# A change to a kernel

A Trainium2 kernel in raw Bass. Each change is traced through the code before it is run; then its result is given, and at the end why.

## The inputs

From the reference program:

~~~python
kernel_name = 'mk_flamingo_gated_d1_seqx_r8_d10e80'
~~~

The reference program's inputs, by name, type and shape:

~~~text
x: float32 [32, 64, 512]
ctx_4096: float32 [32, 64, 512]
g_xattn: float32 [1]
g_ffn: float32 [1]
L0_xattn_Wq: float32 [512, 4096]
L0_xattn_Wk: float32 [512, 1024]
L0_xattn_Wv: float32 [512, 1024]
L0_xattn_Wo: float32 [4096, 512]
L0_xattn_q_norm_w: float32 [128]
L0_xattn_k_norm_w: float32 [128]
L0_ffn_gate_w: float32 [513, 3]
L0_ffn_gate_b: float32 [3]
L0_ffn_w1: float32 [3, 512, 512]
L0_ffn_b1: float32 [3, 512]
L0_ffn_w2: float32 [3, 512, 512]
L0_ffn_b2: float32 [3, 512]
~~~

## The kernel

This version passes the check below. Parts that the changes do not touch are left out, as marked.

~~~python
import concourse.bass as bass
from concourse import mybir
from contextlib import ExitStack
B, S, D = 32, 64, 512
HEADS, KVH, HD = 32, 8, 128
GRP = HEADS // KVH
NE = 3
P = 128
CH = D // P
NB = P // S
CELLS = 4
QUARTERS = B // (NB * CELLS)
ITS = KVH // 2
NIT = QUARTERS * ITS
GATED = (QUARTERS - 1) * ITS
UNITS = 2 * CELLS
NUNIT = NIT * UNITS
PIECE = 512
RING = 4
Q0, Q1, KV, O0, O1, SLOTS = 0, 4, 8, 12, 16, 20
FIRST = 8
FIRST_LO = FIRST // 2
TURNS = 20
LATE = 12
# ... lines 25 to 38 left out
def flamingo_block(nc, x, ctx_cols, g_xattn, g_ffn, wq, wk, wv, wo, qnw, knw, gate_w, gate_b, w1, b1, w2, b2, consts, x2_dram, p_dram, q_dram, out):
# ... lines 40 to 49 left out
    w2_v = w2.rearrange("e (c p) n -> p (e c) n", p=P)
    b_rows = out.rearrange("b s d -> (b s) d")
    es = ExitStack()
    with es:
# ... lines 54 to 61 left out
        raw = sb("raw", [P, RING, PIECE])
# ... lines 63 to 65 left out
        first_xn = [rows5[:, (4 - c) * D:(5 - c) * D] for c in range(CELLS)]
# ... lines 67 to 111 left out
        h = raw[:, :, :]
# ... lines 113 to 158 left out
        after = sb("after", [P, 3 * 4 * PIECE])
# ... lines 160 to 171 left out
        v_bank, q_bank = ps_kv0, ps_q[:, :]
# ... lines 173 to 176 left out
        ld = [sem(f"raw_in{i}") for i in range(RING)]
# ... lines 178 to 180 left out
        w_hi_set, w_lo_set = sem("w_hi_set"), sem("w_lo_set")
        xrow_in, crow_in = sem("xrow_in"), sem("crow_in")
        st_a, st_b, st_c, ln_pow, xn_set = (sem(n) for n in ("ln_stats", "ln_moments", "ln_eps", "ln_rstd", "xn_set"))
        lat_t, lat_hi, lat_lo, ctx_hi, ctx_lo = (sem(n) for n in ("lat_transposed", "lat_hi_set", "lat_lo_set", "ctx_hi_set", "ctx_lo_set"))
# ... lines 185 to 190 left out
        vhi_set, vlo_set, kT_set = (sem(n) for n in ("v_hi_set", "v_lo_set", "kT_set"))
# ... lines 192 to 202 left out
        f_w_hi, f_w_lo = sem("f_w_hi"), sem("f_w_lo")
        xt_in = [sem(f"tile_rows_in{k}") for k in range(XBUF)]
        t_hx, t_hturn, t_hhi, t_hlo, t_up, t_b1, t_act, t_sum, t_turn, t_ahi, t_alo, t_down, t_b2, t_y, t_out = (sem(n) for n in (
            "tile_h_set", "tile_h_turned", "tile_hT_hi", "tile_hT_lo", "up_done", "b1_added", "act_set", "act_summed", "act_turned",
            "aT_hi_set", "aT_lo_set", "down_done", "b2_added", "expert_added", "tile_out"))
        def wait(eng, s, value):
            if not isinstance(value, int) or value > 0:
                eng.wait_ge(s, value)
        def since(it, s, back):
            return not isinstance(it, int) or it * UNITS + s >= back
# ... lines 213 to 219 stand in the diff
            return range((s * 5 + 1) // 2, (s * 5 + 6) // 2)
        def v_cell(it, s):
            if is_last(it):
                return (0, 1, 2, None, 3, None, None, None)[s]
            return s if s < CELLS else None
        def is_last(it):
            return isinstance(it, int) and it == NIT - 1
        def k_ahead(it, s):
            return s - CELLS if s >= CELLS and not is_last(it) else None
        def k_turn(it, s):
            if isinstance(it, int) and it == 0 and 1 <= s <= CELLS:
                return s - 1, s - 1, k_bank(True, s - 1)
            if s > CELLS and not is_last(it):
                return it * CELLS + (s - 1), s - 5, k_bank(False, s - 5)
            if s == 0 and not (isinstance(it, int) and it == 0):
                return it * CELLS + 3, 3, k_bank(False, 3)
            return None
        def k_taken(it, s):
            if isinstance(it, int) and it == 0 and 1 <= s <= CELLS:
                return k_turn(it, s)
            if s > CELLS + 1 and not is_last(it):
                return it * CELLS + (s - 2), s - 6, k_bank(False, s - 6)
            if s < 2 and not (isinstance(it, int) and it == 0):
                return it * CELLS + 2 + s, 2 + s, k_bank(False, 2 + s)
            return None
        def k_new(it, s):
            if isinstance(it, int) and it == 0 and s < CELLS:
# ... lines 247 to 250 left out
        def piece_home(t, it, j):
            last = isinstance(it, int) and it == NIT - 1
# ... lines 253 to 262 left out
            if j < 6:
                if isinstance(it, int) and it == 0:
# ... lines 265 to 273 left out
        def k_weights(t, it, s, c):
            if isinstance(it, int) and it == 0 and s >= CELLS:
# ... lines 276 to 284 left out
        def split_kv(it, j):
            return not is_last(it) and j in (4, 5, 14, 15)
        def first_home(t, n):
            return t[:, n * PIECE:(n + 1) * PIECE] if n < 4 else kv_home(t, n - 4)
        def first_raw(n):
            return raw[:, n, :] if n < 4 else first_kv[n - 4].rearrange("p (c n) -> p c n", c=2)
        def raw_piece(it, j):
            v = raw[:, j % RING, :]
# ... lines 293 to 297 left out
        def kvt_cell(t, par, cell):
            if isinstance(cell, int):
# ... lines 300 to 313 left out
        first_bank = (ps_tq, ps_s, ps_o, ps_o)
        def first_cols(cell, src):
            return by_chunk(first_bank[cell][:, :] if src else y[:, CELLS + cell, :], src)
# ... lines 317 to 325 left out
        def iterations(eng, body, ahead=0):
# ... lines 327 to 332 left out
            with eng.Fori(GATED, NIT - 2) as it:
                body(it, QUARTERS - 1)
            body(NIT - 2, QUARTERS - 1)
            body(NIT - 1, QUARTERS - 1)
        def gated(it, q):
            if q in (1, 2):
                return ((it - ITS, it - q * ITS),)
            if q == QUARTERS - 1 and not isinstance(it, int):
# ... lines 341 to 346 left out
        N = NUNIT
        block = es.enter_context(nc.Block())
        @block.sync
        def _(sp):
            def cols(t, c, n, first):
                return t[:, c, first:first + n] if isinstance(first, int) else t[:, c, bass.ds(first, n)]
            def load_piece(it, j):
                n = FIRST + it * TURNS + j
                gp, coming = ((it + k) % ITS if isinstance(it, int) else sp.snap((it + k) % ITS) for k in range(2))
                if not isinstance(it, int) or n >= FIRST + RING:
                    sp.wait_ge(w_lo_set, n - RING + 1 - FIRST_LO)
                else:
                    sp.wait_ge(first_lo if n % 2 else w_lo_set, n % RING // 2 + 1)
                dst = raw[:, j % RING, :]
                last = isinstance(it, int) and it == NIT - 1
                if j < 4:
                    src = cols(wq_v, j, PIECE, gp * (2 * PIECE) + PIECE)
                elif last and j < 8:
                    src = out_rows(gp * (2 * GRP) + j - 4)
                elif last and j < 16:
                    src = w1_v[:, j - 8, :]
                elif last:
                    src = out_rows(gp * (2 * GRP) + GRP + j - 16) if j < 20 else w1_v[:, 2 * CH + j - 20, :]
                elif split_kv(it, j):
                    src = kv_src(j - 4 if j < 6 else j - 12, coming)
                    dst = dst.rearrange("p (c n) -> p c n", c=2)
                elif j < 10:
                    src = out_rows(gp * (2 * GRP) + j - 6)
                elif j < 14:
                    src = cols(wq_v, j - 10, PIECE, coming * (2 * PIECE))
                else:
                    src = out_rows(gp * (2 * GRP) + GRP + j - 16)
                sp.dma_start(dst, src).then_inc(ld[j % RING], 16)
            def out_rows(r):
                return wo_v[:, r, :] if isinstance(r, int) else wo_v[:, bass.ds(r, 1), :].rearrange("p a n -> p (a n)")
            def kv_src(j, gp):
                c = slice(j % 2 * 2, j % 2 * 2 + 2)
                t = (wk_v, wv_v)[j // 2]
                return t[:, c, gp * 256:gp * 256 + 256] if isinstance(gp, int) else t[:, c, bass.ds(gp * 256, 256)]
            def row(t, cell):
                return t[:, cell, :] if isinstance(cell, int) else t[:, bass.ds(sp.snap(cell), 1), :].rearrange("p a d -> p (a d)")
            def load_x(it):
                p = it + CELLS
                sp.wait_ge(xn_set, p)
                sp.wait_ge(ctx_lo, p)
                sp.dma_start(xrow, row(x_rows, p)).then_inc(xrow_in, 16)
            def load_ctx(it):
                p = it + CELLS
                sp.wait_ge(xn_set, p + 1)
                sp.dma_start(xrow, row(c_cols, p)).then_inc(crow_in, 16)
            def load_y(q, c):
                sp.wait_ge(x2_out, 16 * (q - 1))
                sp.wait_ge(g_kept, 1 + CELLS * (q - 1))
                if q == 1:
                    sp.wait_ge(ctx_lo, c + 1)
                sp.dma_start(y[:, q % 2 * CELLS + c, :], x_rows[:, q * CELLS + c, :]).then_inc(y_next, 16)
            def store_y(q):
                sp.wait_ge(y_added, (q + 1) * (UNITS * ITS))
# ... lines 405 to 409 left out
                sp.wait_ge(p_out, turned * 16)
                sp.wait_ge(pTlo_set, turned)
                for j in range(4):
                    src = p_dram[half].rearrange("(i k) (j x) -> j k i x", i=4, j=4)
                    sp.dma_start(pT[j * 32:(j + 1) * 32, :].rearrange("k (i x) -> k i x", i=4), src[j]).then_inc(p_in, 16)
            def get_q(turned, half):
                sp.wait_ge(q_out, turned * 16)
                sp.wait_ge(s_done, turned)
# ... lines 418 to 423 stand in the diff
                    get_q(turned, (s + 1) % 2)
                coming = [(it, j) for j in pieces_of(it, s + 1)] if s < UNITS - 1 else [(it + 1, j) for j in pieces_of(it + 1, 0)]
                if isinstance(it, int) and it == 0 and s == 0:
# ... lines 427 to 437 stand in the diff
            def iteration_loads(it, ctx=True, x=True, y_of=None):
                for s in range(UNITS):
                    unit_loads(it, s)
                    if ctx and s == 2:
                        load_ctx(it)
                    if y_of is not None and s < CELLS:
                        load_y(y_of, s)
                    if x and s == CELLS:
                        load_x(it + 1)
# ... lines 447 to 463 left out
            for c in range(CH):
                sp.dma_start(raw[:, c, :], wq_v[:, c, 0:PIECE]).then_inc(ld[c], 16)
            for j in range(CH):
                sp.dma_start(first_raw(4 + j), kv_src(j, 0)).then_inc(kv_in[j], 16)
            sp.dma_start(y[:, CELLS + 1, :], c_cols[:, 1, :]).then_inc(c_in[1], 16)
            for c in range(2, CELLS):
                sp.dma_start(y[:, c, :], x_rows[:, c, :]).then_inc(x_in[c], 16)
                sp.dma_start(y[:, CELLS + c, :], c_cols[:, c, :]).then_inc(c_in[c], 16)
            for j in range(4):
# ... lines 473 to 489 stand in the diff
            store_y(0)
            with sp.Fori(ITS + 1, 2 * ITS) as it:
                iteration_loads(it)
            iteration_loads(2 * ITS, y_of=2)
            store_y(1)
            with sp.Fori(2 * ITS + 1, GATED - 1) as it:
                iteration_loads(it)
            iteration_loads(GATED - 1, x=False)
# ... lines 498 to 500 left out
            for s in range(UNITS):
                unit_loads(NIT - 2, s)
                if s == 0:
                    sp.wait_ge(g_kept, 1 + n12)
                    sp.wait_ge(ctx_lo, NIT)
                    sp.dma_start(masks, consts[:, P:4 * P]).then_inc(s_masks, 16)
                if s == 1:
                    sp.wait_ge(w_sum, 1)
                    sp.dma_start(b1_sb, b1.rearrange("e d -> (e d)").partition_broadcast(P)).then_inc(b1_in, 16)
                if s == 6:
# ... lines 511 to 537 stand in the diff
            sp.dma_start(b2_sb, b2.rearrange("e d -> (e d)").partition_broadcast(P)).then_inc(b2_in, 16)
            sp.dma_start(gw_late, gate_w[0:D, :].rearrange("d e -> (d e)").partition_broadcast(P)).then_inc(gw_in2, 16)
            sp.wait_ge(y_added, NUNIT)
            sp.dma_start(x2_rows[:, n12:n12 + CELLS, 0:D], y_last).then_inc(x2_out, 16)
            for t in range(NT):
                store_tile(t)
                if t + XBUF == TILES[0]:
                    sp.wait_ge(r_gate, 2)
                    sp.dma_start(x2_rows[:, n12:n12 + CELLS, D:ROW], stat[:, 0:CELLS, :]).then_inc(stat_out, 16)
# ... lines 547 to 555 left out
        def _(pool):
            pow_ = lambda out, a, n: nc.gpsimd.tensor_tensor(out, a, half[:, 0:n], ALU.pow)
            def low_piece(it, j):
                n = FIRST + it * TURNS + j
                pool.wait_ge(w_hi_set, n + 1)
                nc.gpsimd.tensor_tensor(piece_home(w_lo, it, j), raw_piece(it, j), as_fp32(piece_home(w_hi, it, j)),
                                        ALU.subtract).then_inc(w_lo_set, 1)
            def first_low(n):
                pool.wait_ge(w_hi_set, n + 1)
                nc.gpsimd.tensor_tensor(first_home(w_lo, n), first_raw(n), as_fp32(first_home(w_hi, n)),
                                        ALU.subtract).then_inc(w_lo_set, 1)
# ... lines 567 to 581 left out
            def iteration(it, q):
                for s in range(UNITS):
                    i = it * UNITS + s
                    start = isinstance(it, int) and it == 0
# ... lines 586 to 618 left out
            for n in range(0, FIRST, 2):
                first_low(n)
            ln_power(1)
            iterations(pool, iteration)
            for k in range(LATE):
                pool.wait_ge(f_w_hi, k + 1)
                nc.gpsimd.tensor_tensor(late_home(False, k), raw[:, k % RING, :], as_fp32(late_home(True, k)),
                                        ALU.subtract).then_inc(f_w_lo, 1)
# ... lines 627 to 629 left out
        def _(act_e):
            def high_piece(it, j):
                if isinstance(it, int) and it == 0 and j == 18:
                    act_e.wait_ge(k_done, 2 * CELLS)
                act_e.wait_ge(ld[j % RING], 16 * ((FIRST + it * TURNS) // 4 + j // 4) if isinstance(it, int) else
                              it * (4 * TURNS) + 16 * (FIRST // 4 + j // 4))
                nc.scalar.activation(piece_home(w_hi, it, j), raw_piece(it, j), ACT.Copy).then_inc(w_hi_set, 1)
            def first_high(n):
                act_e.wait_ge(ld[n] if n < 4 else kv_in[n - 4], 16)
                nc.scalar.activation(first_home(w_hi, n), first_raw(n), ACT.Copy).then_inc(w_hi_set, 1)
            def q_part(i, bank):
                act_e.wait_ge(q_done, i + 1)
                wait(act_e, q_out, 16 * i)
                for g in range(GRP):
                    last = nc.scalar.activation(q_blocks[:, g * HD:(g + 1) * HD], bank[:, g * HD:(g + 1) * HD], ACT.Square,
                                                accum_out=ssq[:, 0, g:g + 1])
                last.then_inc(q_sq, 1)
# ... lines 647 to 650 left out
            def o_high(m):
                act_e.wait_ge(o_done, m + 1)
                nc.scalar.activation(oT_hi[:, :, :, :], ps_o[:, :].rearrange("p (b g s) -> p g b s", b=NB, g=GRP),
                                     ACT.Copy).then_inc(oThi_set, 1)
            def put_q(i, half):
                act_e.wait_ge(q_turn, i + 1)
                act_e.dma_start(q_dram[half], q_blocks).then_inc(q_out, 16)
# ... lines 658 to 667 left out
            def softmax(m):
                act_e.wait_ge(max_set, m + 1)
                wait(act_e, p_turn, m)
                for r in range(GRP):
                    last = nc.scalar.activation(prob[:, r, :], ps_s[:, r * HD:(r + 1) * HD], ACT.Exp,
                                                bias=nmax[:, r:r + 1], accum_out=rsum[:, r:r + 1])
                last.then_inc(exp_set, 1)
            def first_turned(cell, src):
                hi_set = (ctx_hi, lat_hi)[src]
                if src:
                    act_e.wait_ge(lat_t, cell + 1)
                else:
                    act_e.wait_ge(c_in[cell], 16)
                nc.scalar.activation(prep_dst(kvt_hi, 0, cell, src), first_cols(cell, src), ACT.Copy).then_inc(hi_set, 1)
# ... lines 682 to 685 left out
                nc.scalar.activation(xn, row, ACT.Abs, scale=gate_rstd[:, j:j + 1], bias=gate_shift[:, j:j + 1],
                                     accum_out=asum[:, bass.ds(act_e.snap(k), 1)]).then_inc(g_abs, 1)
            def iteration(it, q):
                start = isinstance(it, int) and it == 0
                for s in range(UNITS):
                    i = it * UNITS + s
                    pieces, k = list(pieces_of(it, s)), k_new(it, s)
                    if not start:
# ... lines 694 to 706 stand in the diff
                        router_exp(0)
                    for j in pieces:
                        high_piece(it, j)
                    for j, (cell_no, cell) in enumerate(gated(it, q)):
                        if s == strength_unit(q, j):
                            at = act_e.snap(cell + (q - 1) % 2 * CELLS)
                            gate_strength(it - ITS, cell_no, j, y[:, bass.ds(at, 1), :].rearrange("p a d -> p (a d)"))
                    if k and not (start and s):
                        k_part(k[0], k[2])
                    if v_cell(it, s) is not None:
                        v_part(it, v_cell(it, s))
                    if k and start and s:
# ... lines 719 to 738 stand in the diff
                    row = act_e.value_load(slot_t[0][0:1, NB * t + b:NB * t + b + 1], min_val=0, max_val=B - 1)
                    act_e.dma_start(xt[t][b * half:(b + 1) * half, :], x2_dram[bass.ds(row * S, S), :]).then_inc(xt_in[t], 16)
            def late_high(k):
                act_e.wait_ge(ld[k % RING], 16 * ((FIRST + NIT * TURNS + 4) // 4 + k // RING))
                nc.scalar.activation(late_home(True, k), raw[:, k % RING, :], ACT.Copy).then_inc(f_w_hi, 1)
            def router_exp(k):
                act_e.wait_ge(r_lgt, k + 1)
                nc.scalar.activation(homes[k]["r3"][2], homes[k]["r3"][1], ACT.Exp).then_inc(r_exp, 1)
# ... lines 747 to 777 left out
            first_turned(0, 1)
            first_high(2)
            first_high(3)
            first_turned(0, 0)
            act_e.wait_ge(s_par, 64)
            nc.scalar.activation(small[:, 2:4], small[:, 0:2], ACT.Tanh).then_inc(s_tanh, 1)
            for n in range(4, FIRST):
                first_high(n)
# ... lines 786 to 814 stand in the diff
            for n in range(4, STEPS + 1):
                if n % 2 and (n + 1) // 2 < NT:
                    h_high((n + 1) // 2)
                a_high(n - 1)
                if n < STEPS:
                    functions(n)
                if 6 <= n < 6 + CELLS:
                    late_strength(n - 6)
# ... lines 823 to 825 left out
        def _(dve):
# ... lines 827 to 845 left out
            def ln_apply(p, row, dst):
                dve.wait_ge(ln_pow, p + 1)
                V.tensor_scalar(dst, row, mean[:, 0:1], rstd[:, 0:1], ALU.subtract, ALU.mult).then_inc(xn_set, 1)
            def first_ln(c):
                dve.wait_ge(x_in[c], 16)
                ln_stats(c, y[:, c, :])
                ln_apply(c, y[:, c, :], first_xn[c])
            def first_low(cell, src):
                hi_set, lo_set = ((ctx_hi, ctx_lo), (lat_hi, lat_lo))[src]
                dve.wait_ge(hi_set, cell + 1)
                V.tensor_tensor(prep_dst(kvt_lo, 0, cell, src), first_cols(cell, src),
                                as_fp32(prep_dst(kvt_hi, 0, cell, src)), ALU.subtract).then_inc(lo_set, 1)
            def rows_turned(p, dst_hi, dst_lo, src):
                hi_set, lo_set = ((ctx_hi, ctx_lo), (lat_hi, lat_lo))[src]
                if src:
                    dve.wait_ge(lat_t, p + 1)
# ... lines 862 to 892 left out
            def v_low(it, c):
                dve.wait_ge(vhi_set, it * CELLS + c + 1)
                V.scalar_tensor_tensor(v_lo[:, c, :, :, :], by_pair(v_bank), tanh_x, as_fp32(v_hi[:, c, :, :, :]),
                                       ALU.mult, ALU.subtract).then_inc(vlo_set, 1)
# ... lines 897 to 905 left out
            def normalise(m):
                dve.wait_ge(exp_set, m + 1)
                V.reciprocal(rinv[:, :], rsum[:, :]).then_inc(inv_set, 1)
                dve.wait_ge(inv_set, m + 1)
                V.tensor_tensor(prob, prob, rinv[:, :].unsqueeze(2).to_broadcast([P, GRP, HD]), ALU.mult).then_inc(p_set, 1)
            def turn_p(m):
                dve.wait_ge(p_set, m + 1)
                wait(dve, p_out, 16 * m)
                turn_blocks(ps_tp[:, :], p_blocks).then_inc(p_turn, 1)
            def add_y(m, slot):
                dve.wait_ge(y_done, m + 1)
                yt = y[:, slot, :] if isinstance(slot, int) else y[:, bass.ds(slot, 1), :].rearrange("p a d -> p (a d)")
                V.tensor_tensor(yt, ps_y[:, :], yt, ALU.add).then_inc(y_added, 1)
# ... lines 919 to 925 left out
            def gate_dot(q, k, j, e, row, cell):
                if e == 0:
                    dve.wait_ge(gw_in, 16)
                    dve.wait_ge(y_added, cell + (q * (UNITS * ITS) - CELLS + 1))
# ... lines 930 to 1093 left out
            chain_steps = {(NIT - 2, 0): (gate_weights,), (NIT - 2, 1): (router_sums, router_logits), (NIT - 2, 2): (router_scores, router_top),
                           (NIT - 2, 3): (picked, router_gates), (NIT - 2, 5): (row_stats,), (NIT - 2, 6): (sort_rank,),
                           (NIT - 1, 0): (sort_slots, sort_place), (NIT - 1, 1): (sort_tables,)}
# ... lines 1097 to 1108 left out
            def iteration(it, q):
                start, final = (isinstance(it, int) and it == k for k in (0, NIT - 1))
                prep = prep_stage(it, q)
                p, gp = it + CELLS, (it % ITS if isinstance(it, int) else dve.snap(it - q * ITS))
                if isinstance(it, int):
                    before = (it * UNITS - CELLS + 2 * UNITS * ITS) // (UNITS * ITS) % 2 * CELLS
                elif q == 0:
                    before = 0
                else:
                    before = dve.snap((it * UNITS - CELLS) // (UNITS * ITS) % 2 * CELLS)
                for s in range(UNITS):
                    i = it * UNITS + s
                    new, taken = k_new(it, s), k_taken(it, s)
                    if since(it, s, 2):
# ... lines 1123 to 1125 left out
                    if since(it, s, 5):
                        if s < 5:
                            add_y(i - 5, before + (s + 3) % CELLS)
                        else:
                            if s == 5:
                                wait(dve, y_next, q * (16 * CELLS))
                            add_y(i - 5, q % 2 * CELLS + s - 5)
                    if since(it, s, 4):
                        o_low(i - 4)
                    if final and s == 7:
                        add_b1(0)
                    if start and s == 1:
                        first_ln(3)
                    if s == prep:
                        dve.wait_ge(xrow_in, it * 16 + 16)
                        ln_stats(p, xrow)
                    if s == prep + 1:
                        if q:
                            dve.wait_ge(g_kept, it + (1 - ITS))
                        ln_apply(p, xrow, xn)
# ... lines 1146 to 1162 stand in the diff
                        k_sum(0)
                        first_ln(2)
                    if new and not start:
                        k_sum(new[0])
                    gate_parts(it, q, s)
                    if s == prep + 2:
                        par = (q + 1) % 2
                        rows_turned(p, prep_dst(kvt_hi, par, gp, 1), prep_dst(kvt_lo, par, gp, 1), 1)
                    if s == prep + 3:
                        par = (q + 1) % 2
                        rows_turned(p, prep_dst(kvt_hi, par, gp, 0), prep_dst(kvt_lo, par, gp, 0), 0)
                    if v_cell(it, s) is not None:
                        v_low(it, v_cell(it, s))
                    if new and start and s:
                        k_sum(new[0])
                    if new:
                        scale_k(new[0], new[2])
                    for step in chain_steps.get((it, s), ()) if isinstance(it, int) else ():
# ... lines 1181 to 1189 stand in the diff
                dve.wait_ge(xt_in[t % XBUF], 32 * (t // XBUF + 1))
                wait(dve, t_hturn, t - 1)
                rows = xt[t % XBUF]
                V.tensor_scalar(hx[t % 2], rows[:, 0:D], rows[:, MEAN:MEAN + 1], rows[:, RSTD:RSTD + 1],
                                ALU.subtract, ALU.mult).then_inc(t_hx, 1)
            def h_low(t):
                dve.wait_ge(t_hhi, t + 1)
                V.tensor_tensor(hT_lo[t % 2], h_bank, as_fp32(hT_hi[t % 2]), ALU.subtract).then_inc(t_hlo, 1)
# ... lines 1198 to 1201 left out
            def add_b1(n):
                chosen[n] = expert_of(dve, n)
                dve.wait_ge(t_up, n + 1)
                wait(dve, t_act, n - 1)
                V.tensor_tensor(t1[n % 2], up_bank[n % 2], b1_sb[:, bass.ds(chosen[n] * D, D)], ALU.add).then_inc(t_b1, 1)
            def add_functions(n):
                dve.wait_ge(t_act, n + 1)
                V.tensor_tensor(f_one[n % 2], f_one[n % 2], f_two[n % 2], ALU.add).then_inc(t_sum, 1)
# ... lines 1210 to 1228 left out
            first_low(0, 1)
            first_piece_low(3)
            first_low(0, 0)
# ... lines 1232 to 1236 left out
            V.tensor_scalar(kw, small[:, 7:8], float(HD) ** 0.5, None, ALU.mult).then_inc(s_kw, 1)
            dve.wait_ge(s_kw, 1)
            first_ln(1)
            dve.wait_ge(s_tanh, 1)
            iterations(dve, iteration)
            o_low(N - 4)
            row_max(N - 2)
            add_y(N - 5, CELLS + 3)
# ... lines 1245 to 1275 stand in the diff
                add_b2(n)
            add_expert(0)
            add_y(N - 1, CELLS + 3)
            add_functions(3)
            add_expert(1)
            def late_stats(k):
                dve.wait_ge(y_added, NUNIT)
                for c in range(CELLS):
# ... lines 1284 to 1286 left out
            def late_apply(k):
                dve.wait_ge(l_pow, 1)
                dve.wait_ge(stat_out, 16)
                dve.wait_ge(f_w_lo, LATE)
# ... lines 1291 to 1310 left out
            for n in range(4, STEPS + 2):
                if n < STEPS:
                    add_b1(n)
                    if n % 2 and (n + 1) // 2 < NT:
                        h_low((n + 1) // 2)
# ... lines 1316 to 1322 left out
                if n < STEPS:
                    add_functions(n)
# ... lines 1325 to 1327 left out
        def _(pe):
# ... lines 1329 to 1338 left out
            def turn_into(bank, rows, done):
                for c in range(CH):
                    last = nc.tensor.transpose(bank[:, c * P:(c + 1) * P], rows[:, c * P:(c + 1) * P], ident)
                last.then_inc(done, 1)
# ... lines 1343 to 1360 left out
            def weigh_v(m, s):
                pe.wait_ge(pTlo_set, m + 2)
                wait(pe, oTlo_set, m)
                c, hh = s % CELLS, s // CELLS
                for b in range(NB):
                    last = split_product(ps_o[:, b * GRP * S:(b + 1) * GRP * S], [
                        (v_hi[:, c, b, hh, :], v_lo[:, c, b, hh, :], pT_hi[:, b, :], pT_lo[:, b, :])])
                last.then_inc(o_done, 1)
            def scores(m, s):
                pe.wait_ge(q_in, 64 * (m + 1))
                wait(pe, exp_set, m)
                c, hh = s % CELLS, s // CELLS
                for r in range(GRP):
                    last = mm(ps_s[:, r * HD:(r + 1) * HD], qT[:, r * P:(r + 1) * P], kT[:, c, r // 2, hh, :], start=True, stop=True)
                last.then_inc(s_done, 1)
            def project_o(m, s):
                pe.wait_ge(oTlo_set, m + 1)
                wait(pe, y_added, m)
                flat = lambda t, h: t[:, h, :, :].rearrange("p b s -> p (b s)")
                w = O0 if s < CELLS else O1
                split_product(ps_y[:, :], [(flat(oT_hi, h), flat(oT_lo, h), w_slot(w_hi, w + h), w_slot(w_lo, w + h))
                                           for h in range(GRP)]).then_inc(y_done, 1)
            def first_chunk(c):
                pe.wait_ge(first_lo if c % 2 else w_lo_set, c // 2 + 1)
            def turn_rows(it, i, s, q):
                p = it + CELLS
                if s == prep_stage(it, q) + 2:
                    pe.wait_ge(xn_set, p + 1)
                    pe.wait_ge(lat_lo, p)
                    if q:
                        pe.wait_ge(g_dot, it * NE + (1 - ITS * NE))
                    turn_into(ps_tq, xn, lat_t)
# ... lines 1393 to 1407 left out
            def iteration(it, q):
                start, last_but_one = (isinstance(it, int) and it == k for k in (0, NIT - 2))
                par, prep, p = q % 2, prep_stage(it, q), it + CELLS
                for s in range(UNITS):
                    i = it * UNITS + s
                    if s == 0:
                        if not start:
                            pe.wait_ge(w_lo_set, it * TURNS + 2 - FIRST_LO)
                            pe.wait_ge(lat_lo, (q + 1) * CELLS)
                            pe.wait_ge(ctx_lo, p if q < QUARTERS - 1 else NIT)
                    if s == CELLS:
                        pe.wait_ge(w_lo_set, it * TURNS + 12 - FIRST_LO)
                    if start and s < CELLS:
                        pe.wait_ge(lat_lo, s + 1)
# ... lines 1422 to 1427 stand in the diff
                        if not k_new(it, s):
                            return
                        number, c_, bank_ = k_new(it, s)
                        if start and s < CELLS:
                            if s == 0:
                                pe.wait_ge(first_lo, 3)
                                pe.wait_ge(w_lo_set, 3)
                            else:
                                pe.wait_ge(kT_set, s)
                            pe.wait_ge(ctx_lo, s + 1)
                        elif s == CELLS:
                            pe.wait_ge(w_lo_set, it * TURNS + 14 - FIRST_LO)
                            pe.wait_ge(vlo_set, it * CELLS + CELLS)
                        else:
                            pe.wait_ge(kT_set, it * CELLS + (s - 1))
                        ahead = s >= CELLS and isinstance(it, int) and it % ITS == ITS - 1
                        if ahead and q < QUARTERS - 1 and s == UNITS - 1:
                            pe.wait_ge(lat_lo, p + 1)
                            pe.wait_ge(ctx_lo, p + 1)
                        project_pair(bank_, 1 - par if ahead else par, c_, lambda t, c: k_weights(t, it, s, c)).then_inc(k_done, 1)
                    def next_v():
                        if v_cell(it, s) is None:
                            return
                        if start and s == 0:
                            pe.wait_ge(first_lo, FIRST - FIRST_LO)
                            pe.wait_ge(w_lo_set, FIRST_LO)
                        elif s == 0:
                            pe.wait_ge(w_lo_set, it * TURNS + 4 - FIRST_LO)
                            pe.wait_ge(kT_set, it * CELLS + 3)
                        else:
                            pe.wait_ge(vlo_set, it * CELLS + v_cell(it, s))
                        if start and s:
                            pe.wait_ge(ctx_lo, s + 1)
                        project_pair(v_bank, par, v_cell(it, s), v_weights).then_inc(v_done, 1)
                    if start and s == 0:
                        next_k()
                        pe.wait_ge(xn_set, 2)
                        turn_into(first_bank[1], first_xn[1], lat_t)
                        next_v()
# ... lines 1467 to 1479 stand in the diff
                        pe.wait_ge(lat_lo, NIT)
                        pe.wait_ge(g_dot, n12 * NE)
                        strength_sums(0)
                    if since(it, s, 4):
                        if s == 0:
                            pe.wait_ge(w_lo_set, it * TURNS + 8 - FIRST_LO)
                        if s == CELLS:
                            pe.wait_ge(w_lo_set, it * TURNS + (16 if is_last(it) else 18) - FIRST_LO)
# ... lines 1488 to 1496 stand in the diff
                        weigh_v(i - 3, (s - 3) % UNITS)
                    if start:
                        turn_rows(it, i, s, q)
                    if is_last(it) and s == 6:
                        pe.wait_ge(w_lo_set, FIRST_LO + it * TURNS + 16)
                        up(0)
                    if since(it, s, 1):
                        if 1 <= s <= CELLS:
                            pe.wait_ge(kT_set, it * CELLS + s)
                        scores(i - 1, (s - 1) % UNITS)
            chosen = {}
            def up(n):
                chosen[n] = expert_of(pe, n)
                pe.wait_ge(t_hlo, n // 2 + 1)
                wait(pe, t_b1, n - 1)
                hi, lo = hT_hi[n // 2 % 2], hT_lo[n // 2 % 2]
                split_product(up_bank[n % 2], [
                    (hi[:, c * P:(c + 1) * P], lo[:, c * P:(c + 1) * P], chosen_cols(kvt_hi, n, c), chosen_cols(kvt_lo, n, c))
                    for c in range(CH)]).then_inc(t_up, 1)
            def chosen_cols(t, n, c):
                return t[:, bass.ds(chosen[n] * ECOLS + c * D, D)]
            def turn_h(t):
                pe.wait_ge(t_hx, t + 1)
                wait(pe, t_hlo, t)
                turn_into(h_bank, hx[t % 2], t_hturn)
            def turn_act(n):
                pe.wait_ge(t_sum, n + 1)
                wait(pe, t_alo, n - 1)
                turn_into(turn_bank[n % 2], f_one[n % 2], t_turn)
            def down(n):
                pe.wait_ge(t_alo, n + 1)
                wait(pe, t_y, n - 1)
                hi, lo = aT_hi[n % 2], aT_lo[n % 2]
                split_product(down_bank[n % 2], [
                    (hi[:, f * P:(f + 1) * P], lo[:, f * P:(f + 1) * P], chosen_cols(w_hi, n, f), chosen_cols(w_lo, n, f))
                    for f in range(CH)]).then_inc(t_down, 1)
                del chosen[n]
            pe.wait_ge(s_cst, 16)
# ... lines 1535 to 1554 stand in the diff
            down(0)
# ... lines 1556 to 1562 stand in the diff
            down(1)
            for n in range(4, STEPS + 2):
                if n < STEPS:
                    up(n)
                if n % 2 and (n + 1) // 2 < NT:
                    turn_h((n + 1) // 2)
                if n <= STEPS:
                    turn_act(n - 1)
# ... lines 1571 to 1611 left out
~~~

## The check

Each version is built for the chip and then run in the instruction-level simulator with its race detector on. The run must end, and the outputs must be finite and agree with the reference within bounds. A version can fail by a data race, a semaphore race, a deadlock, NaN or inf, wrong values, a read of memory that it has not written, or a refusal by the build. The simulator fills memory that was never written with NaN and refuses most reads of bytes that still belong to an earlier tile.

## Change 1, to the kernel above

~~~diff
--- before.py
+++ after.py
@@ -213,7 +213,7 @@
         def prep_stage(it, q):
             if q == QUARTERS - 1:
                 return -UNITS
-            return CELLS if isinstance(it, int) and it == 0 else 0
+            return 2 if isinstance(it, int) and it == 0 else 0
         def pieces_of(it, s):
             if isinstance(it, int) and it == NIT - 1:
                 return range(s * 3, s * 3 + 3)
@@ -418,6 +418,12 @@
                 for j in range(4):
                     src = q_dram[half].rearrange("(i k) (j x) -> j k i x", i=4, j=4)
                     sp.dma_start(qT[j * 32:(j + 1) * 32, :].rearrange("k (i x) -> k i x", i=4), src[j]).then_inc(q_in, 16)
+            def late_load(k):
+                if k < RING:
+                    sp.wait_ge(w_lo_set, FIRST_LO + NIT * TURNS + 4 + k - RING + 1)
+                else:
+                    sp.wait_ge(f_w_lo, k - RING + 1)
+                sp.dma_start(raw[:, k % RING, :], w2_v[:, k, :]).then_inc(ld[k % RING], 16)
             def unit_loads(it, s):
                 if since(it, s, 1):
                     turned = it * UNITS + s if isinstance(it, int) else sp.snap(it * UNITS + s)
@@ -427,11 +433,15 @@
                     coming = [(0, j) for j in pieces_of(0, 1) if j >= RING]
                 if is_last(it) and s == UNITS - 1:
                     coming = []
-                for where, j in coming[:1]:
+                if is_last(it) and s == UNITS - 1:
+                    late_load(1)
+                for where, j in [] if is_last(it) else coming[:1]:
                     load_piece(where, j)
                 if since(it, s, 2):
                     turned = it * UNITS + s - 1 if isinstance(it, int) else sp.snap(it * UNITS + (s - 1))
                     put_p(turned, s % 2)
+                    for where, j in coming[:1] if is_last(it) else []:
+                        load_piece(where, j)
                     get_p(turned, s % 2)
                 for where, j in coming[1:]:
                     load_piece(where, j)
@@ -473,17 +483,18 @@
                 load_piece(0, j)
             for s in range(UNITS):
                 unit_loads(0, s)
-                if s == 2:
+                if s == 1:
                     load_x(0)
                 if s >= CELLS:
                     load_y(1, s - CELLS)
+                if s == 4:
+                    load_ctx(0)
                 if s == 6:
-                    load_ctx(0)
+                    load_x(1)
             sp.dma_start(gw_all, gate_w[0:D, :].rearrange("d e -> (d e)").partition_broadcast(P)).then_inc(gw_in, 16)
             sp.dma_start(gwl[:, :], gate_w[D:D + 1, :].rearrange("d e -> (d e)").partition_broadcast(P)).then_inc(f_bias, 16)
             sp.dma_start(gb[:, :], gate_b.partition_broadcast(P)).then_inc(f_bias, 16)
             sp.dma_start(cst[:, P:P + ROWS], consts[:, 4 * P:4 * P + ROWS]).then_inc(s_rows, 16)
-            load_x(1)
             with sp.Fori(1, ITS) as it:
                 iteration_loads(it)
             iteration_loads(ITS)
@@ -511,27 +522,24 @@
                     sp.wait_ge(r_gate, 1)
                     sp.dma_start(x2_rows[:, 0:n12, D:ROW], stat[:, :, :]).then_inc(stat_out, 16)
             for s in range(UNITS):
+                if s == UNITS - 1:
+                    late_load(0)
                 unit_loads(NIT - 1, s)
-            def late_load(k):
-                if k < RING:
-                    sp.wait_ge(w_lo_set, FIRST_LO + NIT * TURNS + 4 + k - RING + 1)
-                else:
-                    sp.wait_ge(f_w_lo, k - RING + 1)
-                sp.dma_start(raw[:, k % RING, :], w2_v[:, k, :]).then_inc(ld[k % RING], 16)
-            late_load(0)
-            get_q(N, 1)
-            late_load(1)
             late_load(2)
             late_load(3)
+            get_q(N, 1)
+            late_load(4)
             put_p(N - 1, 0)
-            late_load(4)
+            late_load(5)
             get_p(N - 1, 0)
-            late_load(5)
+            late_load(6)
+            late_load(7)
+            late_load(8)
             put_p(N, 1)
-            late_load(6)
             get_p(N, 1)
-            for k in range(7, LATE):
-                late_load(k)
+            late_load(9)
+            late_load(10)
+            late_load(11)
             sp.wait_ge(pTlo_set, 1 + NUNIT)
             load_tile(3)
             sp.wait_ge(o_done, NUNIT)
@@ -694,13 +702,13 @@
                         high_piece(it, pieces.pop(0))
                     if since(it, s, 2):
                         softmax(i - 2)
+                    q_part(i, q_bank)
                     if is_last(it) and s == 6:
                         h_high(0)
-                    q_part(i, q_bank)
                     if since(it, s, 3):
                         p_high(i - 3)
-                    if start and s == 0:
-                        first_turned(1, 1)
+                    if start and s < 3:
+                        first_turned(s + 1, 1)
                     if start and s in (1, 2):
                         first_turned(s + 1, 0)
                     if isinstance(it, int) and it == NIT - 2 and s == 2:
@@ -719,20 +727,21 @@
                         k_part(k[0], k[2])
                     if start and s == 0:
                         first_turned(1, 0)
-                        first_turned(2, 1)
-                    if start and s == 1:
-                        first_turned(3, 1)
-                    if not is_last(it):
-                        put_q(i, s % 2)
-                    if since(it, s, 3):
-                        o_high(i - 3)
-                    if is_last(it):
+                    if is_last(it) and s == UNITS - 1:
+                        late_high(0)
+                        late_high(1)
+                    short = is_last(it) and s in (3, 5, 7)
+                    if not short:
                         put_q(i, s % 2)
                     if is_last(it) and s == 2:
                         act_e.wait_ge(tab_set, 1)
                         act_e.wait_ge(stat_out, 16)
                     if is_last(it) and s in (2, 4, 6):
                         load_first(s // 2 - 1)
+                    if since(it, s, 3):
+                        o_high(i - 3)
+                    if short:
+                        put_q(i, s % 2)
             def load_first(t):
                 half = P // NB
                 for b in range(NB):
@@ -786,29 +795,29 @@
             act_e.wait_ge(s_tanh, 1)
             iterations(act_e, iteration)
             softmax(N - 2)
-            late_high(0)
             p_high(N - 3)
+            late_high(2)
+            late_high(3)
             h_high(1)
-            late_high(1)
-            late_high(2)
+            late_high(4)
+            softmax(N - 1)
             o_high(N - 3)
-            late_high(3)
-            softmax(N - 1)
             p_high(N - 2)
+            late_high(5)
+            late_high(6)
             functions(0)
+            late_high(7)
+            late_high(8)
             o_high(N - 2)
-            late_high(4)
-            late_high(5)
             a_high(0)
-            late_high(6)
             p_high(N - 1)
-            late_high(7)
+            late_high(9)
             functions(1)
+            late_high(10)
+            late_high(11)
             functions(2)
             o_high(N - 1)
             a_high(1)
-            for k in range(8, LATE):
-                late_high(k)
             h_high(2)
             a_high(2)
             functions(3)
@@ -1146,17 +1155,17 @@
                     if since(it, s, 2):
                         normalise(i - 2)
                         turn_p(i - 2)
-                    if final and s == 6:
-                        h_low(0)
                     if taken and start and s <= CELLS:
                         k_turned(*taken)
                     sum_q(i)
+                    if final and s == 6:
+                        h_low(0)
                     if since(it, s, 3):
                         p_low(i - 3)
                     if start and s in (1, 2):
                         first_low(s + 1, 0)
-                    if start and s == 0:
-                        first_low(1, 1)
+                    if start and s < 3:
+                        first_low(s + 1, 1)
                     scale_q(i, q_bank)
                     turn_q(i, q_bank)
                     if start and s == 0:
@@ -1181,9 +1190,6 @@
                         step(0)
                     if start and s == 0:
                         first_low(1, 0)
-                        first_low(2, 1)
-                    if start and s == 1:
-                        first_low(3, 1)
                     if final and s == 5:
                         h_rows(0)
             def h_rows(t):
@@ -1245,31 +1251,31 @@
             dve.wait_ge(q_out, 16 * N)
             h_rows(1)
             normalise(N - 2)
+            turn_p(N - 2)
             p_low(N - 3)
-            turn_p(N - 2)
             h_low(1)
             add_y(N - 4, CELLS + 0)
             row_max(N - 1)
+            normalise(N - 1)
             o_low(N - 3)
-            normalise(N - 1)
             turn_p(N - 1)
             p_low(N - 2)
-            add_y(N - 3, CELLS + 1)
             dve.wait_ge(p_out, 16 * N)
             add_b1(1)
+            add_functions(0)
+            add_y(N - 3, CELLS + 1)
+            add_b1(2)
             o_low(N - 2)
-            add_functions(0)
             h_rows(2)
-            add_b1(2)
             a_low(0)
             p_low(N - 1)
             add_y(N - 2, CELLS + 2)
             add_functions(1)
             add_b1(3)
+            add_functions(2)
             o_low(N - 1)
+            h_low(2)
             a_low(1)
-            add_functions(2)
-            h_low(2)
             a_low(2)
             dve.wait_ge(b2_in, 16)
             for n in range(4):
@@ -1422,6 +1428,13 @@
                     if not start or s:
                         pe.wait_ge(q_turn, i)
                     project_q(i, s, par, q_bank, first_chunk if start and s == 0 else None)
+                    if start and s in (1, 2):
+                        pe.wait_ge(xn_set, s + 2)
+                        pe.wait_ge(lat_lo, s + 1)
+                        turn_into(first_bank[s + 1], first_xn[s + 1], lat_t)
+                    if is_last(it) and s == 6:
+                        pe.wait_ge(vlo_set, NIT * CELLS)
+                        turn_h(0)
                     if k_turn(it, s):
                         turn_k(*k_turn(it, s))
                     def next_k():
@@ -1467,13 +1480,6 @@
                     else:
                         next_v()
                         next_k()
-                    if start and s == 0:
-                        pe.wait_ge(xn_set, 3)
-                        turn_into(first_bank[2], first_xn[2], lat_t)
-                    if start and s == 1:
-                        pe.wait_ge(xn_set, 4)
-                        pe.wait_ge(lat_lo, 3)
-                        turn_into(first_bank[3], first_xn[3], lat_t)
                     if not start:
                         turn_rows(it, i, s, q)
                     if last_but_one and s == 1:
@@ -1488,9 +1494,6 @@
                         project_o(i - 4, (s - 4) % UNITS)
                     if last_but_one and s == 3:
                         picks(0)
-                    if is_last(it) and s == 6:
-                        pe.wait_ge(vlo_set, NIT * CELLS)
-                        turn_h(0)
                     if since(it, s, 3):
                         if 3 <= s < 3 + CELLS:
                             pe.wait_ge(vlo_set, it * CELLS + (s - 2))
@@ -1535,20 +1538,20 @@
             pe.wait_ge(xn_set, 1)
             turn_into(first_bank[0], first_xn[0], lat_t)
             iterations(pe, iteration, ahead=1)
-            pe.wait_ge(w_lo_set, FIRST_LO + NIT * TURNS)
-            project_o(N - 4, 4)
-            turn_h(1)
-            weigh_v(N - 3, 5)
-            scores(N - 1, 7)
             pe.wait_ge(q_turn, N)
             pe.wait_ge(w_lo_set, FIRST_LO + NIT * TURNS + 4)
             up(1)
+            turn_h(1)
+            project_o(N - 4, 4)
+            scores(N - 1, 7)
+            weigh_v(N - 3, 5)
+            up(2)
             project_o(N - 3, 5)
             weigh_v(N - 2, 6)
-            up(2)
             turn_act(0)
+            up(3)
             project_o(N - 2, 6)
-            up(3)
+            turn_h(2)
             weigh_v(N - 1, 7)
             pe.wait_ge(exp_set, N)
             pe.wait_ge(f_w_lo, 8)
@@ -1556,7 +1559,6 @@
             pe.wait_ge(p_turn, N)
             turn_act(1)
             project_o(N - 1, 7)
-            turn_h(2)
             turn_act(2)
             pe.wait_ge(oTlo_set, N)
             pe.wait_ge(f_w_lo, LATE)
~~~

### Trace

1. The diff, hunk by hunk.
- `prep_stage`: iteration 0 returns 2 in place of 4.
- SP: `late_load` moves up. In the last iteration `load_piece` moves behind `put_p`, and `late_load(1)` is issued at s=7 (`raw`, `ld`).
- SP iteration 0: `load_x(0)` goes from s=2 to s=1, `load_ctx(0)` from 6 to 4, and `load_x(1)` to s=6 (`xrow`, `xrow_in`, `crow_in`).
- SP tail: `late_load(0)` moves before `unit_loads(NIT - 1, 7)`, and the other late loads are re-interleaved.
- ACT: `h_high(0)` goes behind `q_part`; `first_turned(s+1, 1)` runs for s=0..2; late highs, `put_q`, `o_high` and `load_first` are reordered.
- ACT tail is reordered.
- DVE: `h_low(0)` goes behind `sum_q`; `first_low(s+1, 1)` runs for s=0..2.
- DVE tail is reordered.
- PE: the turns of first cells 2 and 3 move to s=1 and 2; `turn_h(0)` moves earlier; the tail is reordered.

2. Constants. NB = 2, QUARTERS = 32/8 = 4, ITS = 4, NIT = 16, NUNIT = 128. For it=0, q=0 the prep stages on DVE become s=2 (stats), s=3 (apply), s=4 (latent rows turned) and s=5 (context rows turned). With the old value they were s=4, 5, 6, 7.

3. Does the row load arrive before the stats at s=2? SP issues `unit_loads(0, 1)` and then `load_x(0)`. In `load_x`, `p = it + CELLS` = 4, followed by `sp.wait_ge(xn_set, p)` and `sp.wait_ge(ctx_lo, p)`. The load therefore needs xn_set >= 4 and ctx_lo >= 4 before `dma_start(xrow, ...)` can add 16 to `xrow_in`.

4. xn_set reaches 4. `first_ln(c)` adds one each: cell 0 before the iterations (PE's `pe.wait_ge(xn_set, 1)` precedes them), `first_ln(1)` in the printed preamble, `first_ln(2)` at s=0, and `first_ln(3)` under `if start and s == 1`. Four are reached in DVE unit 1. This wait can be met.

5. When does ctx_lo reach 4? `first_low(cell, 0)` adds one each. `first_low(0, 0)` stands before the iterations, giving 1. `if start and s == 0: first_low(1, 0)` at the end of unit 0 gives 2. `if start and s in (1, 2): first_low(s + 1, 0)` gives 3 in unit 1 and 4 in unit 2. The next increment is `rows_turned(4, ..., 0)` at s = prep + 3 = 5. The fourth increment is therefore cell 3, in DVE unit 2.
The ACT side agrees: `first_turned(s + 1, 0)` for s in (1, 2) makes ctx_hi 4 only in ACT unit 2. PE also agrees, waiting `ctx_lo, s + 1` in unit s.

6. The order inside DVE unit 2 with prep = 2. After `add_y`/`o_low` (inactive) come
`if s == prep: dve.wait_ge(xrow_in, it * 16 + 16)` and `ln_stats(p, xrow)`,
then the prep + 1 branch, then `normalise(i - 2)`, `turn_p`, `sum_q(i)`, and only then `first_low(3, 0)`. DVE's own program stops at the wait for xrow_in >= 16 before it reaches the instruction that brings ctx_lo from 3 to 4.
SP in turn stops in `load_x(0)` at ctx_lo >= 4 before it issues the DMA that raises xrow_in. Each waits for the other.

7. Could another increment break the cycle? xrow_in is raised by `load_x` in the printed lines, and the threshold `it * 16 + 16` gives exactly one load per iteration, the first being `load_x(0)`. An extra earlier load would upset those counts. For ctx_lo, the thresholds `c + 1` in `load_y` and `s + 1` on PE match one increment per cell, with cell 3 as the fourth. `first_low(3, 0)` also waits ctx_hi >= 4. The left-out preamble lines cannot hold a fifth context low without shifting every later count, such as `load_x(1)` at ctx_lo >= 5. The cycle stands.

8. The earlier placement is compared for arithmetic only. With prep = 4, DVE passed `first_low(3, 0)` in unit 2 and waited xrow_in in unit 4, so SP's ctx_lo >= 4 was met in between. Lowering prep to 2 puts the consumer ahead of the producer of its own condition. Issuing the load one unit earlier on SP does not help, because the wait inside `load_x` is unchanged.

9. Other iteration 0 moves, briefly. PE's turn of cell 2 at s=1 waits xn_set >= 3 and lat_lo >= 2. The latter comes from DVE `first_low(1, 1)` in unit 0, so it closes. The turn of cell 3 at s=2 waits xn_set >= 4 and lat_lo >= 3, the latter from DVE unit 1; it closes too. It writes `ps_o`, which `first_bank` gives to both cells 2 and 3, and the lat_lo wait covers DVE's read of cell 2. The first `weigh_v` on `ps_o` comes at s=3, where its `pTlo_set` wait is met behind cell 3's `first_low` in DVE's order.

10. Last iteration, briefly. `late_load(0)` waits w_lo_set >= 4 + 320 + 4 + 0 - 4 + 1 = 325. Pool's work on the pieces of units up to 7 is fed by loads already issued in unit 6, whose `coming` covers unit 7's pieces 21..23. `late_load(1)` needs 326 likewise. No closed wait is visible there. The tail reorderings of `up`, `turn_h` and `project_o` come far after the stop of step 6.

11. Forecast. The first fault met is in iteration 0, unit 2, and holds on every schedule: DVE waits for xrow_in 16, and SP withholds that load until ctx_lo is 4, which only the same DVE queue can supply later. ACT, PE and Pool then starve behind DVE. No value is compared before this stop, so a hang is expected.

Verdict before the run: it deadlocks (chance of passing: 3 in 100).

### Result

The version deadlocked.

~~~text
DeadlockException: Deadlock detected!
simulate(): machine quiescent with 37 timeline(s) still parked — deadlock:
  core 0 I-11154: parked on SemWait { wait: SyncWait { sync_type: semaphore, id: 160, ant_name: Some("kT_set"), wait_mode: sem_ge_imm, wait_value: Some(2), wait_reg: None }, receive_overhead_ns: 12 }
  core 0 I-3625: parked on SemWait { wait: SyncWait { sync_type: semaphore, id: 148, ant_name: Some("q_eps"), wait_mode: sem_ge_imm, wait_value: Some(3), wait_reg: None }, receive_overhead_ns: 35 }
  core 0 I-4643: parked on SemWait { wait: SyncWait { sync_type: semaphore, id: 141, ant_name: Some("k_done"), wait_mode: sem_ge_imm, wait_value: Some(3), wait_reg: None }, receive_overhead_ns: 8 }
[cut]
~~~

## Trying a fix

Step 6 found this cycle. In the message, "kT_set" 2 fits PE's `next_k` in unit 2, and "q_eps" 3 and "k_done" 3 likewise count third units: `k_turned` and `sum_q(2)` stand behind DVE's blocked `xrow_in` wait. Starting at stage 3 puts `first_low(3, 0)` ahead of it.

~~~diff
--- before.py
+++ after.py
@@ -214,5 +214,5 @@
             if q == QUARTERS - 1:
                 return -UNITS
-            return 2 if isinstance(it, int) and it == 0 else 0
+            return 3 if isinstance(it, int) and it == 0 else 0
         def pieces_of(it, s):
             if isinstance(it, int) and it == NIT - 1:
~~~

DVE now brings `ctx_lo` to 4 in unit 2 and waits for `xrow_in` in unit 3. The apply, latent turn and context turn follow in units 4, 5 and 6, in step with `load_ctx(0)` after unit 4 and `load_x(1)` after unit 6. No count changes. The main risk is a fault hidden so far in the large reordering of the last iteration and the tails, followed by a left-out use of the prep stage. Chance of passing: 72 in 100.

The patched version passed the check.

The run confirms that stage 3 breaks the cycle and that no hidden fault fails the check; the patched version was not run on a chip. It cures the fault and gives up one of the two units by which the change advanced the stages. Setting iteration 0's `xrow_in` wait and `ln_stats` together behind `first_low(3, 0)` in unit 2 might keep stage 2, untried. That `sum_q(2)` bears on "q_eps" rests on left-out lines.

## Why change 1 failed

The rule comes from the code: a queue cannot reach an increment that stands behind its own unmet wait. In the passing kernel `prep_stage` returned 4 for iteration 0, so `first_low(3, 0)` ran two units before the xrow_in wait. A chip would hang too (not run); the Trainium skill's "Debugging Trainium Hangs" names unsatisfiable semaphore waits as a cause.

The trace in hindsight. Steps 5 and 6 decided it, and they hold. Step 7 reasons about left-out preamble lines from printed thresholds; the deadlock and the pass of the patched version, which alters only the stage that `prep_stage` returns, bear that reasoning out. Step 4 takes the first xn_set increment from a left-out line, inferred from PE's wait for 1. The moves closed in steps 9 and 10 also stand in the patched version, whose pass supports those closings in the simulator.

To carry over. When a consumer stage is moved earlier on an in-order engine, check every wait in front of the DMA that feeds it, and whether any of the awaited increments comes later on that same engine than the moved wait, or depends on something that does. Moving the DMA's issue earlier does not loosen the waits inside it.
